# A change to a kernel

A Trainium2 kernel in Tile for eight cores. Each change is traced through the code before it is run; then its result is given, and at the end why.

## The reference

~~~python
import numpy as np
import jax
import jax.numpy as jnp
def _softmax(x, axis=-1):
    return jax.nn.softmax(x, axis=axis)
def _gelu(x):
    return jax.nn.gelu(x, approximate=True)
def _silu(x):
    return jax.nn.silu(x)
def _sigmoid(x):
    return jax.nn.sigmoid(x)
def _layernorm(x, axis=-1, eps=1e-05):
    m = jnp.mean(x, axis=axis, keepdims=True)
    v = jnp.var(x, axis=axis, keepdims=True)
    return (x - m) / jnp.sqrt(v + eps)
def _scatter_add(tgt, idx, src, axis=0):
    return tgt.at[idx].add(src)
def _segment_sum(src, seg, n):
    return jax.ops.segment_sum(src, seg, n)
kernel_name = 'mk_seq_preln_d1_jaxref_r8_9f2772'
def setup_float32(seed: int=0):
    np.random.seed(seed)
    _w = jnp.asarray
    def _L0_attn_setup():
        import jax, jax.numpy as jnp
        import numpy as np
        NUM_HEADS = 1
        LN_EPS = 1e-05
        key = jax.random.key(0)
        ks = jax.random.split(key, 4)
        B, L, D = (8, 512, 128)
        x = jax.random.normal(ks[0], (B, L, D), dtype=jnp.float32)
        qkv_w = jax.random.normal(ks[1], (3 * D, D), dtype=jnp.float32) * np.float32(np.sqrt(1.0 / D))
        qkv_b = jnp.zeros((3 * D,), dtype=jnp.float32)
        proj_w = jax.random.normal(ks[2], (D, D), dtype=jnp.float32) * np.float32(np.sqrt(1.0 / D))
        proj_b = jnp.zeros((D,), dtype=jnp.float32)
        return {'x': x, 'norm_w': jnp.ones((D,), dtype=jnp.float32), 'norm_b': jnp.zeros((D,), dtype=jnp.float32), 'qkv_w': qkv_w, 'qkv_b': qkv_b, 'proj_w': proj_w, 'proj_b': proj_b}
    _L0_attn_in = _L0_attn_setup()
    def _L0_ffn_setup():
        import jax, jax.numpy as jnp
        import numpy as np
        E, D, F = (8, 128, 512)
        B, S = (4, 256)
        def _layernorm(x, g, b, eps=1e-05):
            mu = jnp.mean(x, axis=-1, keepdims=True)
            var = jnp.var(x, axis=-1, keepdims=True)
            return (x - mu) * jax.lax.rsqrt(var + eps) * g + b
        key = jax.random.key(0)
        ks = jax.random.split(key, 5)
        return {'input_features': jax.random.normal(ks[0], (B, S, D), jnp.float32), 'centroids': jax.random.normal(ks[1], (E, D), jnp.float32) * 0.1, 'ln_g': jnp.ones((E, D), jnp.float32), 'ln_b': jnp.zeros((E, D), jnp.float32), 'w1': jax.random.normal(ks[2], (E, F, D), jnp.float32) * (1.0 / np.sqrt(D).astype(np.float32)), 'b1': jnp.zeros((E, F), jnp.float32), 'w2': jax.random.normal(ks[3], (E, D, F), jnp.float32) * (1.0 / np.sqrt(F).astype(np.float32)), 'b2': jnp.zeros((E, D), jnp.float32)}
    _L0_ffn_in = _L0_ffn_setup()
    _d = {'L0_attn_x': _L0_attn_in['x'], 'L0_attn_norm_w': _L0_attn_in['norm_w'], 'L0_attn_norm_b': _L0_attn_in['norm_b'], 'L0_attn_qkv_w': _L0_attn_in['qkv_w'], 'L0_attn_qkv_b': _L0_attn_in['qkv_b'], 'L0_attn_proj_w': _L0_attn_in['proj_w'], 'L0_attn_proj_b': _L0_attn_in['proj_b'], 'L0_ffn_centroids': _L0_ffn_in['centroids'], 'L0_ffn_ln_g': _L0_ffn_in['ln_g'], 'L0_ffn_ln_b': _L0_ffn_in['ln_b'], 'L0_ffn_w1': _L0_ffn_in['w1'], 'L0_ffn_b1': _L0_ffn_in['b1'], 'L0_ffn_w2': _L0_ffn_in['w2'], 'L0_ffn_b2': _L0_ffn_in['b2']}
    _x0 = _d['L0_attn_x']
    _d['L0_attn_x'] = jax.random.normal(jax.random.fold_in(jax.random.key(0), 1), (16, 256, 128), dtype=_x0.dtype)
    del _x0
    return _d
def reference_float32(L0_attn_x, L0_attn_norm_w, L0_attn_norm_b, L0_attn_qkv_w, L0_attn_qkv_b, L0_attn_proj_w, L0_attn_proj_b, L0_ffn_centroids, L0_ffn_ln_g, L0_ffn_ln_b, L0_ffn_w1, L0_ffn_b1, L0_ffn_w2, L0_ffn_b2):
    def _L0_attn_ref(x, norm_w, norm_b, qkv_w, qkv_b, proj_w, proj_b):
        import jax, jax.numpy as jnp
        import numpy as np
        NUM_HEADS = 1
        LN_EPS = 1e-05
        B, L, D = x.shape
        H = NUM_HEADS
        mu = jnp.mean(x, axis=-1, keepdims=True)
        var = jnp.mean(jnp.square(x - mu), axis=-1, keepdims=True)
        h = (x - mu) / jnp.sqrt(var + LN_EPS) * norm_w + norm_b
        qkv = h @ qkv_w.T + qkv_b
        qkv = qkv.reshape(B * H, L // H, 3, D)
        q, k, v = (qkv[..., 0, :], qkv[..., 1, :], qkv[..., 2, :])
        scale = np.float32(1.0 / np.sqrt(L // H))
        w = jax.nn.softmax(jnp.einsum('ncq,nck->nqk', q, k * scale), axis=2)
        a = jnp.einsum('nqk,nck->ncq', w, v)
        a = a.reshape(B, L, D)
        return a @ proj_w.T + proj_b + x
    def _L0_ffn_ref(input_features, centroids, ln_g, ln_b, w1, b1, w2, b2):
        import jax, jax.numpy as jnp
        import numpy as np
        E, D, F = (8, 128, 512)
        B, S = (4, 256)
        def _layernorm(x, g, b, eps=1e-05):
            mu = jnp.mean(x, axis=-1, keepdims=True)
            var = jnp.var(x, axis=-1, keepdims=True)
            return (x - mu) * jax.lax.rsqrt(var + eps) * g + b
        Bf, Sf, Df = input_features.shape
        x = input_features.reshape(-1, Df)
        aff = x @ centroids.T
        assign = jnp.argmax(aff, axis=1)
        order = jnp.argsort(assign)
        xs = x[order]
        es = assign[order]
        alpha = jax.nn.sigmoid(jnp.take_along_axis(aff[order], es[:, None], axis=1))
        nE = centroids.shape[0]
        y = jnp.zeros_like(xs)
        for e in range(nE):
            h = _layernorm(xs, ln_g[e], ln_b[e])
            h = jax.nn.relu(h @ w1[e].T + b1[e])
            ye = xs + h @ w2[e].T + b2[e]
            y = y + jnp.where((es == e)[:, None], ye, 0.0)
        out_sorted = alpha * y + (1.0 - alpha) * xs
        inv = jnp.argsort(order)
        return out_sorted[inv].reshape(Bf, Sf, Df)
    x = L0_attn_x
    x = x + _L0_attn_ref(_layernorm(x, axis=-1), L0_attn_norm_w, L0_attn_norm_b, L0_attn_qkv_w, L0_attn_qkv_b, L0_attn_proj_w, L0_attn_proj_b)
    x = x + _L0_ffn_ref(_layernorm(x, axis=-1), L0_ffn_centroids, L0_ffn_ln_g, L0_ffn_ln_b, L0_ffn_w1, L0_ffn_b1, L0_ffn_w2, L0_ffn_b2)
    return x
_drawn_inputs = setup_float32
def setup_float32(seed=0):
    import zlib
    import numpy as np
    out = dict(_drawn_inputs(seed))
    spreads = {'L0_attn_norm_w': (1.0, 0.2),
     'L0_attn_norm_b': (0.0, 0.1),
     'L0_attn_qkv_b': (0.0, 0.1),
     'L0_attn_proj_b': (0.0, 0.1),
     'L0_ffn_ln_g': (1.0, 0.2),
     'L0_ffn_ln_b': (0.0, 0.41),
     'L0_ffn_b1': (0.0, 0.422),
     'L0_ffn_b2': (0.0, 0.305)}
    factors = {}
    for name, (base, spread) in spreads.items():
        noise = np.random.default_rng([zlib.crc32(name.encode()), seed]).standard_normal(out[name].shape)
        drawn = base * np.exp(spread * noise) if base else spread * noise
        out[name] = jnp.asarray(drawn.astype(out[name].dtype))
    for name, factor in factors.items():
        out[name] = (out[name] * factor).astype(out[name].dtype)
    return out
def setup_inputs():
    return {k: jnp.asarray(v).astype(jnp.bfloat16) for k, v in setup_float32(0).items()}
def reference(**inputs):
    out = reference_float32(**{k: v.astype(jnp.float32) for k, v in inputs.items()})
    return jax.tree.map(lambda v: v.astype(jnp.bfloat16), out)
~~~

## The kernel

This version passes the check below.

~~~python
import math
import concourse.bass as bass
from concourse import mybir
from concourse.libnrt import PhysicalAddress
from concourse.replica_groups import get_dma_mask_from_physical, logical_to_physical_core_id
FP32 = mybir.dt.float32
BF16 = mybir.dt.bfloat16
FP16 = mybir.dt.float16
I16 = mybir.dt.int16
I32 = mybir.dt.int32
ACTF = mybir.ActivationFunctionType
ALU = mybir.AluOpType
AX = mybir.AxisListType
EPS = 1e-5
CAP = 64
ALLAX = ("core_a", "core_b", "hbm")
def input_shard_spec():
    return {
        "L0_attn_x": (ALLAX, None, None),
        "L0_ffn_ln_g": (ALLAX, None),
        "L0_ffn_ln_b": (ALLAX, None),
        "L0_ffn_w1": (ALLAX, None, None),
        "L0_ffn_b1": (ALLAX, None),
        "L0_ffn_w2": (ALLAX, None, None),
    }
def bf16(v):
    m, e = math.frexp(v)
    return math.ldexp(round(m * 256), e - 8)
def kernel(tc, ins, outs):
    nc = tc.nc
    out = outs[0]
    groups = [list(range(8))]
    x = ins["L0_attn_x"]
    ET = mybir.EngineType
    with (
        tc.sbuf_pool(name="sb", bufs=1) as sb,
        tc.psum_pool(name="ps", bufs=7) as ps,
        tc.psum_pool(name="psd", bufs=1) as psd,
        tc.manual_schedule(engines={ET.PE, ET.Activation, ET.DVE, ET.Pool}),
    ):
        def T(shape, dt, name):
            return sb.tile(shape, dt, name=name)
        def PS(dt=FP32):
            n = 512 if dt == FP32 else 1024
            return ps.tile([128, n], dt, name="ps", tag="ps")
        mm = nc.tensor.matmul
        tr = nc.tensor.transpose
        V, A, G = nc.vector, nc.scalar, nc.gpsimd
        xb = T([128, 4, 128], BF16, "xb")
        nc.sync.dma_start(
            out=xb[:].rearrange("p (n j) d -> p n j d", j=2),
            in_=x[:, :, :].rearrange("n (p j) d -> p n j d", j=2),
        )
        A.preload_act_table_set("natural_log_exp_and_others")
        wqkv = T([128, 3, 128], BF16, "wqkv")
        A.dma_start(out=wqkv[:], in_=ins["L0_attn_qkv_w"][:, :].rearrange("(c p) d -> p c d", p=128))
        def zeros(eng, t):
            eng.memset(t.bitcast(FP32), 0.0)
        def col(name, src, eng):
            t = T([128, 1], BF16, name)
            eng.dma_start(out=t[:], in_=src.rearrange("(p o) -> p o", o=1))
            return t
        def row0(name, src, n, eng):
            t = T([128, n], BF16, name)
            zeros(V, t[:])
            eng.dma_start(out=t[0:1, :], in_=src)
            return t
        nwc = col("nwc", ins["L0_attn_norm_w"][:], nc.sync)
        w1s = T([128, 4, 128], BF16, "w1s")
        A.dma_start(out=w1s[:], in_=ins["L0_ffn_w1"][0, :, :].rearrange("(p c) d -> p c d", c=4))
        nbc = col("nbc", ins["L0_attn_norm_b"][:], nc.sync)
        bqp = row0("bqp", ins["L0_attn_qkv_b"][:].rearrange("(o f) -> o f", o=1), 384, nc.sync)
        b1p = row0("b1p", ins["L0_ffn_b1"][:, :], 512, nc.sync)
        c8 = T([128, 128], BF16, "c8")
        zeros(V, c8[:])
        nc.sync.dma_start(out=c8[0:8, :], in_=ins["L0_ffn_centroids"][:, :])
        wp = T([128, 128], BF16, "wp")
        nc.sync.dma_start(out=wp[:], in_=ins["L0_attn_proj_w"][:, :])
        pbc = col("pbc", ins["L0_attn_proj_b"][:], nc.sync)
        w2s = T([128, 512], BF16, "w2s")
        nc.sync.dma_start(out=w2s[:], in_=ins["L0_ffn_w2"][0, :, :])
        b2q = T([128, 4, 128], BF16, "b2q")
        zeros(V, b2q[:])
        for i in range(4):
            nc.sync.dma_start(out=b2q[8 * i:8 * i + 8, i, :], in_=ins["L0_ffn_b2"][:, :])
        b2p = T([128, 1024], BF16, "b2p")
        ohT = T([128, 128], BF16, "ohT")
        ohs = T([128, 128], BF16, "ohs")
        ident = T([128, 128], BF16, "ident")
        zeros(G, ident[:])
        G.affine_select(out=ident[:], in_=ident[:], compare_op=ALU.not_equal, fill=1.0, base=0,
                        pattern=[[-1, 128]], channel_multiplier=1)
        idm = T([128, 128], FP16, "idm")
        zeros(G, idm[:])
        G.affine_select(out=idm[:], in_=idm[:], compare_op=ALU.not_equal, fill=1.0, base=-1,
                        pattern=[[-1, 128]], channel_multiplier=1)
        G.memset(idm[0:1, 0:127], -1.0)
        gc = col("gc", ins["L0_ffn_ln_g"][0, :], nc.gpsimd)
        lbc = col("lbc", ins["L0_ffn_ln_b"][0, :], nc.gpsimd)
        ones = T([128, 128], BF16, "ones")
        V.memset(ones[:], 1.0)
        e0 = T([128, 128], BF16, "e0")
        zeros(V, e0[:])
        V.memset(e0[0:1, :], 1.0)
        e127 = T([128, 128], BF16, "e127")
        zeros(V, e127[:])
        V.memset(e127[0:1, 127:128], 1.0)
        z = T([128, 4, 130], FP16, "z")
        V.memset(z[:, :, 128:129], 1.0)
        z2 = T([128, 4, 130], BF16, "z2")
        EPS2 = EPS * EPS / (1.0 + EPS)
        eps1 = T([128, 1], FP32, "eps1")
        V.memset(eps1[:], EPS)
        eps2 = T([128, 1], FP32, "eps2")
        V.memset(eps2[:], EPS2)
        mcap = T([128, 1], FP32, "mcap")
        V.memset(mcap[:], -float(CAP))
        epc = T([128, 1], BF16, "epc")
        root = (128 * EPS2) ** 0.5
        hi = bf16(root)
        V.memset(epc[:], 0.0)
        V.memset(epc[0:1, :], hi)
        V.memset(epc[32:33, :], bf16(root - hi))
        ex = T([128, 4, 1], FP32, "ex")
        V.memset(ex[:], -0.5)
        exh = T([128, 4, 1], FP32, "exh")
        V.memset(exh[:], 0.5)
        bpt = T([128, 128], FP16, "bpt")
        zeros(V, bpt[:])
        icm = T([128, 137], FP16, "icm")
        V.memset(icm[:, 136:137], 1.0 / 128)
        id16 = T([128, 128], FP16, "id16")
        utri = T([128, 128], BF16, "utri")
        off = T([128, 32], BF16, "off")
        iop = T([128, 4], FP32, "iop")
        iot = T([128, 8 * CAP], I16, "iot")
        res = [T([128, 4, 256], BF16, f"res{k}") for k in range(4)]
        def clear(k):
            zeros(G, res[k][:, 1 - k % 2:4, :])
        scr = psd.tile([128, 512], FP32, name="scr", tag="scr")
        def keep_busy(k):
            for _ in range(k):
                mm(scr[:, 0:128], ident[:], ident[:], start=True, stop=True)
        def power(out, in0, eps, exponent, name, eng=G):
            t = T(list(in0.shape), FP32, name)
            eng.tensor_scalar(out=t[:], in0=in0, scalar1=eps, scalar2=None, op0=ALU.add)
            G.tensor_tensor(out=out, in0=t[:], in1=exponent, op=ALU.pow)
        keep_busy(20)
        st = T([128, 4, 6], FP32, "st")
        mv = T([128, 4, 2], FP32, "mv")
        s12 = T([128, 4, 1], FP32, "s12")
        r12 = T([128, 4, 1], FP32, "r12")
        r1 = T([128, 4, 1], FP32, "r1")
        nwf = T([128, 2], FP32, "nwf")
        ba = T([128, 128], FP16, "ba")
        be = T([128, 128], BF16, "be")
        rho = T([128, 4, 1], FP32, "rho")
        def half(n):
            return slice(2 * n, 2 * n + 2)
        def norm(i):
            V.tensor_scalar(out=z[:, i, 0:128], in0=xb[:, i, :], scalar1=mv[:, i, 0:1],
                            scalar2=r12[:, i, :], op0=ALU.subtract, op1=ALU.mult)
        def stats(i):
            V.bn_stats(out=st[:, i, :], in_=xb[:, i, :])
        def aggr(i):
            V.bn_aggr(out=mv[:, i, :], in_=st[:, i, :])
        lv = T([128, 4, 1], FP32, "lv")
        lw = T([128, 4, 1], FP32, "lw")
        def root(out, in_, t, bias, exponent):
            A.activation(out=t, in_=in_, func=ACTF.Ln, bias=bias)
            A.activation(out=out, in_=t, func=ACTF.Exp, scale=exponent)
        def rstd(n):
            root(r12[:, half(n), :], mv[:, half(n), 1:2], lv[:, half(n), :], eps2[:], -0.5)
        stats(0)
        stats(1)
        aggr(0)
        aggr(1)
        rstd(0)
        stats(2)
        stats(3)
        aggr(2)
        aggr(3)
        G.tensor_copy(out=nwf[:, 0:1], in_=nwc[:])
        V.tensor_scalar(out=ba[:, 0:127], in0=idm[:, 0:127], scalar1=nwf[:, 0:1], scalar2=None, op0=ALU.mult)
        G.tensor_copy(out=ba[:, 127:128], in_=nbc[:])
        norm(0)
        norm(1)
        G.tensor_copy(out=nwf[:, 1:2], in_=gc[:])
        G.tensor_copy(out=be[:, 127:128], in_=lbc[:])
        G.tensor_scalar(out=be[:, 0:127], in0=idm[:, 0:127], scalar1=nwf[:, 1:2], scalar2=None, op0=ALU.mult)
        G.iota(iot[:], pattern=[[1, 8 * CAP]], base=0, channel_multiplier=0)
        clear(0)
        pt = PS(BF16)
        for c in range(3):
            tr(pt[:, c * 128:(c + 1) * 128], wqkv[:, c, :], ident[:])
        wT = T([128, 384], FP16, "wT")
        A.copy(out=wT[:, 0:256], in_=pt[:, 0:256])
        rstd(1)
        A.copy(out=wT[:, 256:384], in_=pt[:, 256:384])
        V.tensor_copy(out=id16[:], in_=ident[:])
        norm(2)
        norm(3)
        V.tensor_scalar(out=icm[:, 0:128], in0=id16[:], scalar1=-1.0 / 128, scalar2=None, op0=ALU.add)
        keep_busy(3)
        w1T = T([128, 512], BF16, "w1T")
        pq = PS()
        mm(pq[:, 0:256], e127[:], bqp[:, 0:256], start=True, stop=False)
        mm(pq[:, 0:256], ba[:], wT[:, 0:256], start=False, stop=True)
        wqk = T([128, 256], FP16, "wqk")
        wv = T([128, 128], FP16, "wv")
        g = T([128, 2, 128], FP16, "g")
        t1 = T([128, 2, 128], FP16, "t1")
        nmx = T([128, 2], FP32, "nmx")
        pr = T([128, 2, 128], FP16, "pr")
        sm = T([128, 2], FP32, "sm")
        wsend = T([128, 2, 512], BF16, "wsend")
        dg = T([128, 4, 128], FP16, "dg")
        zT = T([128, 512], FP16, "zT")
        wpa = T([128, 138], FP16, "wpa")
        cb = T([128, 8], FP16, "cb")
        pg = [PS(), PS()]
        def gram(n):
            for j in range(2):
                zi = z[:, 2 * n + j, 1:129]
                mm(pg[n][:, 0:128], zi, zi, start=j == 0, stop=j == 1)
        def score(n):
            mm(pg[n][:, 256:384], wqk[:, 0:128], t1[:, n, :], start=True, stop=True)
        def neg_max(n):
            V.tensor_reduce(out=nmx[:, n:n + 1], in_=pg[n][:, 256:384], axis=AX.X, op=ALU.max, negate=True)
        def expo(n):
            A.activation(out=pr[:, n, :], in_=pg[n][:, 256:384], func=ACTF.Exp,
                         bias=nmx[:, n:n + 1], scale=1.0, accum_out=sm[:, n:n + 1])
        wall = [T([128, 8, 512], BF16, f"wall{k}") for k in range(2)]
        weights = tc.collective(replica_groups=groups, shared_outs=[w[:] for w in wall], sems=2)
        cw = weights.__enter__()
        incs = []
        def send_weights(k):
            incs.append(cw.remote_dma_broadcast_einops(wall[k][:], wsend[:, k, :], remote_sem=cw.sems[k],
                                                       repeat="R p f -> S p R f"))
        A.copy(out=wqk[:], in_=pq[:, 0:256])
        gram(0)
        pt1 = [PS(BF16), PS(BF16)]
        for c in range(4):
            tr(pt1[c // 2][:, c % 2 * 128:(c % 2 + 1) * 128], w1s[:, c, :], ident[:])
        A.activation(out=g[:, 0, :], in_=pg[0][:, 0:128], func=ACTF.Copy, scale=1.0 / 16)
        A.copy(out=w1T[:, 0:256], in_=pt1[0][:, 0:256])
        pc = PS()
        mm(pc[:, 0:128], c8[:], ident[:], start=True, stop=True)
        ct = T([128, 8], FP16, "ct")
        pw1 = [PS(), PS()]
        for h in range(2):
            mm(pw1[h][:, 0:256], e127[:], b1p[:].rearrange("o (p c) -> o c p", c=4)[:, 2 * h:2 * h + 2, :],
               start=True, stop=False)
        mm(pg[0][:, 128:256], g[:, 0, :], wqk[:, 128:256], start=True, stop=True)
        gram(1)
        V.tensor_copy(out=ct[:], in_=pc[:, 0:8])
        V.tensor_copy(out=w1T[:, 256:512], in_=pt1[1][:, 0:256])
        A.copy(out=t1[:, 0, :], in_=pg[0][:, 128:256])
        root(r1[:], mv[:, :, 1:2], lw[:], eps1[:], -0.5)
        V.reciprocal(out=s12[:], in_=r12[:])
        mm(pc[:, 128:136], icm[:, 0:128], ct[:], start=True, stop=True)
        V.tensor_scalar(out=g[:, 1, :], in0=pg[1][:, 0:128], scalar1=1.0 / 16, scalar2=None, op0=ALU.mult)
        score(0)
        for h in range(2):
            mm(pw1[h][:, 0:256], be[:], w1T[:, h * 256:(h + 1) * 256], start=False, stop=True)
        mm(pg[1][:, 128:256], g[:, 1, :], wqk[:, 128:256], start=True, stop=True)
        neg_max(0)
        V.tensor_copy(out=icm[:, 128:136], in_=pc[:, 128:136])
        A.copy(out=t1[:, 1, :], in_=pg[1][:, 128:256])
        V.tensor_copy(out=wsend[:, 0, 0:256], in_=pw1[0][:, 0:256])
        A.copy(out=wsend[:, 0, 256:512], in_=pw1[1][:, 0:256])
        clear(3)
        send_weights(0)
        pp = PS()
        mm(pp[:, 0:137], wp[:], icm[:, 0:137], start=True, stop=True)
        mm(pp[:, 144:152], idm[:], icm[:, 128:136], start=True, stop=True)
        mm(pq[:, 256:384], bqp[:, 256:384], e127[:], start=True, stop=False)
        mm(pq[:, 256:384], wT[:, 256:384], ba[:], start=False, stop=True)
        score(1)
        V.scalar_tensor_tensor(out=rho[:], in0=r1[:], scalar=1.0, in1=s12[:], op0=ALU.add, op1=ALU.mult)
        expo(0)
        V.tensor_copy(out=wpa[:, 0:137], in_=pp[:, 0:137])
        neg_max(1)
        pz = PS(FP16)
        for i in range(4):
            tr(pz[:, i * 128:(i + 1) * 128], z[:, i, 1:129], id16[:])
        expo(1)
        V.tensor_copy(out=cb[:], in_=pp[:, 144:152])
        V.tensor_copy(out=bpt[:, 127:128], in_=pbc[:])
        A.copy(out=wv[:], in_=pq[:, 256:384])
        pt2 = PS(BF16)
        w2v = w2s[:].rearrange("d (p c) -> d c p", c=4)
        for c in range(4):
            tr(pt2[:, c * 128:(c + 1) * 128], w2v[:, c, :], ident[:])
        keep_busy(4)
        A.copy(out=zT[:], in_=pz[:, 0:512])
        wps = T([128, 2, 138], FP16, "wps")
        u = T([128, 2, 138], FP16, "u")
        m = T([128, 2, 138], FP16, "m")
        zc = T([128, 4, 8], FP32, "zc")
        pu = [PS(), PS()]
        def diag(i, eng):
            eng.tensor_scalar(out=dg[:, i, :], in0=id16[:], scalar1=rho[:, i, :], scalar2=None, op0=ALU.mult)
        for n in range(2):
            V.reciprocal(out=sm[:, n:n + 1], in_=sm[:, n:n + 1])
            V.tensor_scalar(out=wps[:, n, 0:137], in0=wpa[:, 0:137], scalar1=sm[:, n:n + 1], scalar2=None,
                            op0=ALU.mult)
            mm(pu[n][:, 0:137], pr[:, n, :], wps[:, n, 0:137], start=True, stop=True)
            keep_busy(2)
        pm = [PS(), PS()]
        for n in range(2):
            mm(pm[n][:, 0:137], bpt[:], icm[:, 0:137], start=True, stop=False)
        po = [PS(), PS()]
        pov = [p[:].rearrange("p (j f) -> p j f", j=2) for p in po]
        def own(n):
            for j in range(2):
                mm(pov[n][:, j, 128:129], ones[:], epc[:], start=j == 0, stop=False)
            for j in range(2):
                mm(pov[n][:, j, 0:128], dg[:, 2 * n + j, :], z[:, 2 * n + j, 0:128], start=False, stop=False)
        diag(0, G)
        diag(1, G)
        V.tensor_copy(out=u[:, 0, 0:137], in_=pu[0][:, 0:137])
        for i in range(4):
            mm(pp[:, 160 + 8 * i:168 + 8 * i], zT[:, i * 128:(i + 1) * 128], cb[:], start=True, stop=True)
        A.copy(out=u[:, 1, 0:137], in_=pu[1][:, 0:137])
        A.copy(out=wsend[:, 1, 0:256], in_=pt2[:, 0:256])
        diag(2, V)
        diag(3, V)
        for n in range(2):
            mm(pm[n][:, 0:137], wv[:], u[:, n, 0:137], start=False, stop=True)
            own(n)
        V.tensor_copy(out=m[:, 0, 0:137], in_=pm[0][:, 0:137])
        A.copy(out=m[:, 1, 0:137], in_=pm[1][:, 0:137])
        V.tensor_tensor(out=zc[:], in0=pp[:, 160:192].rearrange("p (i e) -> p i e", i=4),
                        in1=rho[:].to_broadcast([128, 4, 8]), op=ALU.mult)
        V.tensor_copy(out=wsend[:, 1, 256:512], in_=pt2[:, 256:512])
        G.affine_select(out=utri[:], in_=ones[:], compare_op=ALU.is_gt, fill=0.0, base=0,
                        pattern=[[1, 128]], channel_multiplier=-1)
        G.iota(off[:, 0:16].rearrange("p (j e) -> p j e", j=2), pattern=[[0, 2], [CAP, 8]], base=0,
               channel_multiplier=0, allow_small_or_imprecise_dtypes=True)
        G.iota(off[:, 16:32].rearrange("p (j k q) -> p j k q", j=2, q=2), pattern=[[0, 2], [2 * CAP, 4], [-CAP, 2]],
               base=CAP, channel_multiplier=0, allow_small_or_imprecise_dtypes=True)
        G.iota(iop[:], pattern=[[2 * CAP, 4]], base=0, channel_multiplier=1, allow_small_or_imprecise_dtypes=True)
        zeros(G, ohs[:])
        zeros(G, b2p[:])
        clear(1)
        clear(2)
        nc.sync.dma_start(out=b2p[127:128, :], in_=ins["L0_ffn_b2"][:, :].rearrange("(o e) d -> o (e d)", o=1))
        send_weights(1)
        for k in range(2):
            cw.wait_inc(cw.sems[k], incs[k], acquire=[wall[k][:]])
        weights.__exit__(None, None, None)
        pa = [PS(), PS()]
        pav = [p[:, 0:32].rearrange("p (j f) -> p j f", j=2) for p in pa]
        for n in range(2):
            for i in (2 * n, 2 * n + 1):
                mm(pav[n][:, i % 2, 0:9], zT[:, i * 128:(i + 1) * 128], m[:, n, 128:137], start=True, stop=True)
            for i in (2 * n, 2 * n + 1):
                mm(pov[n][:, i % 2, 0:128], zT[:, i * 128:(i + 1) * 128], m[:, n, 0:128], start=False, stop=i % 2 == 1)
        aff = T([128, 4, 8], FP32, "aff")
        mx = T([128, 4, 1], FP32, "mx")
        oh = T([128, 4, 8], BF16, "oh")
        sl = T([128, 4, 8], FP32, "sl")
        slot = T([128, 4, 1], FP32, "slot")
        slh = T([128, 4, 1], FP16, "slh")
        P = T([128, 4, 8 * CAP], BF16, "P")
        v2 = T([128, 4, 1], FP32, "v2")
        junk = T([128, 4, 130], BF16, "junk")
        m2 = T([128, 4, 1], FP32, "m2")
        sbc = T([128, 512], FP16, "sbc")
        cnt = T([128, 16], FP32, "cnt")
        for n in range(2):
            for i in (2 * n, 2 * n + 1):
                A.activation(out=junk[:, i, 0:129], in_=pov[n][:, i % 2, 0:129], func=ACTF.Square, scale=128 ** -0.5,
                             accum_out=v2[:, i, :])
            root(z2[:, half(n), 128:129], v2[:, half(n), :], lv[:, half(n), :], 0.0, 0.5)
        for n in range(2):
            A.copy(out=z2[:, half(n), 0:128], in_=pov[n][:, :, 0:128])
        def r_aff(n):
            V.tensor_tensor(out=aff[:, half(n), :], in0=pav[n][:, :, 0:8], in1=zc[:, half(n), :], op=ALU.add)
        def r_max(n):
            V.tensor_reduce(out=mx[:, half(n), :], in_=aff[:, half(n), :], axis=AX.X, op=ALU.max)
        def r_hot(n):
            V.tensor_tensor(out=oh[:, half(n), :], in0=aff[:, half(n), :],
                            in1=mx[:, half(n), :].to_broadcast([128, 2, 8]), op=ALU.is_equal)
            mm(pa[n][:, 64:80], e0[:], off[:, 16 * n:16 * n + 16], start=True, stop=False)
            mm(pa[n][:, 64:80], utri[:], oh[:, half(n), :].rearrange("p i e -> p (i e)"), start=False, stop=False)
            mm(pa[n][:, 72:80], ones[:], oh[:, 2 * n, :], start=False, stop=True)
        def r_mean(n):
            V.tensor_tensor(out=m2[:, half(n), :], in0=pav[n][:, :, 8:9], in1=mv[:, half(n), 0:1], op=ALU.add)
        def r_slot(n):
            for i in (2 * n, 2 * n + 1):
                V.scalar_tensor_tensor(out=sl[:, i, :], in0=pa[n][:, 64 + 8 * (i % 2):72 + 8 * (i % 2)], scalar=1.0,
                                       in1=oh[:, i, :], op0=ALU.mult, op1=ALU.mult, accum_out=slot[:, i, :])
        def perm(i):
            V.tensor_scalar(out=P[:, i, :], in0=iot[:], scalar1=slot[:, i, :], scalar2=None, op0=ALU.is_equal)
        yf = T([128, 4, 128], FP32, "yf")
        A.copy(out=yf[:, half(0), :], in_=pov[0][:, :, 0:128])
        cm = T([128, 2], FP32, "cm")
        r_aff(0)
        r_max(0)
        keep_busy(6)
        r_hot(0)
        r_aff(1)
        r_max(1)
        r_slot(0)
        keep_busy(3)
        r_hot(1)
        perm(0)
        ohv = oh[:].rearrange("p (n j) e -> p n j e", j=2)
        pk = pa[0][:, 96:112].rearrange("p (n e) -> p n e", n=2)
        mm(pk, ones[:], ohv[:, :, 0, :], start=True, stop=False)
        mm(pk, ones[:], ohv[:, :, 1, :], start=False, stop=True)
        perm(1)
        r_slot(1)
        A.copy(out=slh[:], in_=slot[:])
        A.copy(out=yf[:, half(1), :], in_=pov[1][:, :, 0:128])
        perm(2)
        perm(3)
        V.tensor_tensor(out=ohs[:, 0:32].rearrange("p (i e) -> p i e", i=4), in0=oh[:],
                        in1=z2[:, :, 128:129].to_broadcast([128, 4, 8]), op=ALU.mult)
        r_mean(0)
        r_mean(1)
        keep_busy(6)
        r2 = T([128, 4, 1], FP32, "r2")
        al = T([128, 4, 1], FP32, "al")
        r2p = T([128, 4, 1], FP32, "r2p")
        vs = T([128, 4, 1], FP32, "vs")
        power(r2[:], v2[:], EPS - EPS2, ex[:], "vr2", V)
        G.tensor_tensor(out=al[:], in0=mx[:], in1=r2[:], op=ALU.mult)
        G.tensor_scalar(out=r2p[:], in0=r2[:], scalar1=1.0, scalar2=None, op0=ALU.add)
        zgs = T([128, 8, 128], BF16, "zgs")
        zgv = zgs[:].rearrange("p (k q) (h s) -> p k q h s", q=2, h=2)
        pgz = [PS(), PS(), PS()]
        pb = PS()
        gv = [p[:].rearrange("p (k q s) -> p k q s", k=4, q=2) for p in pgz]
        for i in range(2):
            mm(pgz[0][:], z2[:, i, 1:129], P[:, i, :], start=i == 0, stop=i == 1)
        for i in range(4):
            mm(pb[:, i * 128:(i + 1) * 128], slh[:, i, :].to_broadcast([128, 128]), id16[:], start=True, stop=True)
        for i in range(2, 4):
            for h in range(2):
                mm(pgz[1 + h][:, 0:256], z2[:, i, 1:129],
                   P[:, i, :].rearrange("p (k q s) -> p k q s", k=4, q=2)[:, :, 1 - h, :], start=i == 2, stop=i == 3)
            if i == 2:
                ptb = PS(BF16)
                tr(ptb[:, 0:128], ohs[:], ident[:])
        for q in range(2):
            A.copy(out=zgv[:, :, q, q, :], in_=gv[0][:, :, q, :])
        A.copy(out=ohT[:], in_=ptb[:, 0:128])
        V.tensor_copy(out=sbc[:], in_=pb[:])
        for k in (0, 2):
            V.tensor_copy(out=zgv[:, k:k + 2, 0, 1, :],
                          in_=pgz[1][:, k * 64:k * 64 + 128].rearrange("p (k s) -> p k s", k=2))
        A.copy(out=zgv[:, :, 1, 0, :], in_=pgz[2][:, 0:256].rearrange("p (k s) -> p k s", k=4))
        PT = T([128, 4, 512], BF16, "PT")
        def ptile(k):
            V.tensor_scalar(out=PT[:, k, :], in0=sbc[:], scalar1=iop[:, k:k + 1], scalar2=None, op0=ALU.is_equal)
        base = T([128, 4, 128], FP32, "base")
        flag = T([128, 1], I32, "flag")
        hT = T([128, 8, 512], BF16, "hT")
        ys = T([128, 4, 2, 128], BF16, "ys")
        py = [None] * 8
        pf = [None] * 2
        ph1 = {}
        def up_part(e, n):
            if e not in ph1:
                ph1[e] = PS()
            h = (n + e) % 2
            for c in range(4):
                mm(ph1[e][:, c * 128 + h * CAP:c * 128 + (h + 1) * CAP], wall[0][:, e, c * 128:(c + 1) * 128],
                   zgs[:, e, h * CAP:(h + 1) * CAP], start=True, stop=True)
        def up(e):
            if e in ph1:
                ph = ph1[e]
                up_part(e, 1)
            else:
                ph = PS()
                for c in range(4):
                    mm(ph[:, c * 128:(c + 1) * 128], wall[0][:, e, c * 128:(c + 1) * 128], zgs[:, e, :],
                       start=True, stop=True)
            if e == 7:
                A.activation(out=hT[:, e, 0:256], in_=ph[:, 0:256], func=ACTF.Relu)
                V.tensor_scalar(out=hT[:, e, 256:512], in0=ph[:, 256:512], scalar1=0.0, scalar2=None, op0=ALU.max)
            elif e % 2 == 0:
                A.activation(out=hT[:, e, :], in_=ph[:], func=ACTF.Relu)
            else:
                V.tensor_scalar(out=hT[:, e, :], in0=ph[:], scalar1=0.0, scalar2=None, op0=ALU.max)
        def down(e):
            py[e] = PS()
            o = py[e][:, 0:128]
            for c in range(4):
                mm(o, hT[:, e, c * 128:(c + 1) * 128], wall[1][:, e, c * 128:(c + 1) * 128], start=c == 0, stop=c == 3)
        def yevac(k):
            lo, hi = slice(0, CAP), slice(CAP, 128)
            A.copy(out=ys[lo, k, 0, :], in_=py[2 * k][lo, 0:128])
            V.tensor_copy(out=ys[hi, k, 0, :], in_=py[2 * k + 1][hi, 0:128])
            A.copy(out=ys[hi, k, 1, :], in_=py[2 * k][hi, 0:128])
            V.tensor_copy(out=ys[lo, k, 1, :], in_=py[2 * k + 1][lo, 0:128])
        def scatter(k, n):
            for j in range(2):
                i = 2 * n + j
                mm(pf[n][:, j * 128:(j + 1) * 128], PT[:, k, i * 128:(i + 1) * 128], ys[:, k, n, :],
                   start=False, stop=(k == 3 and j == 1))
        lo, hi = slice(0, CAP), slice(CAP, 128)
        def gate():
            A.activation(out=al[:], in_=al[:], func=ACTF.Exp, scale=-1.0)
            G.tensor_scalar(out=al[:], in0=al[:], scalar1=1.0, scalar2=None, op0=ALU.add)
            G.tensor_tensor(out=vs[:], in0=al[:], in1=v2[:], op=ALU.mult)
            G.tensor_tensor(out=vs[:], in0=al[:], in1=vs[:], op=ALU.mult)
            G.tensor_tensor(out=al[:], in0=vs[:], in1=ex[:], op=ALU.pow)
        for e in (0, 2, 1):
            up_part(e, 0)
        up(0)
        gate()
        for i in range(4):
            G.tensor_scalar(out=base[:, i, :], in0=yf[:, i, :], scalar1=r2p[:, i, :], scalar2=m2[:, i, :],
                            op0=ALU.mult, op1=ALU.add)
        up(1)
        up(2)
        pf[0], pf[1] = psd.tile([128, 512], FP32, name="pf0", tag="scr"), PS()
        for i in range(4):
            mm(pf[i // 2][:, i % 2 * 128:(i % 2 + 1) * 128], ohT[:], b2q[:, i, :], start=i % 2 == 0, stop=False)
        up(3)
        ptile(0)
        up(4)
        down(0)
        down(1)
        yevac(0)
        A.activation(out=cnt[:], in_=pa[0][:, 96:112], func=ACTF.Identity, accum_out=cm[:, 1:2])
        A.activation(out=cnt[:], in_=pa[0][:, 96:112], func=ACTF.Relu, bias=mcap[:], accum_out=cm[:, 0:1])
        ptile(1)
        up(5)
        down(2)
        up(6)
        down(3)
        scatter(0, 0)
        yevac(1)
        V.scalar_tensor_tensor(out=flag[:], in0=cm[:, 1:2], scalar=-512.0, in1=cm[:, 0:1], op0=ALU.add, op1=ALU.add)
        ptile(2)
        up(7)
        down(4)
        scatter(0, 1)
        down(5)
        scatter(1, 0)
        yevac(2)
        ptile(3)
        many = nc.values_load(flag[0:1, 0:1], engines=(ET.PE, ET.Activation, ET.DVE))
        down(6)
        down(7)
        scatter(1, 1)
        scatter(2, 0)
        scatter(2, 1)
        A.copy(out=ys[lo, 3, 0, :], in_=py[6][lo, 0:128])
        A.copy(out=ys[hi, 3, 1, :], in_=py[6][hi, 0:128])
        V.tensor_copy(out=ys[hi, 3, 0, :], in_=py[7][hi, 0:128])
        scatter(3, 0)
        A.copy(out=ys[lo, 3, 1, :], in_=py[7][lo, 0:128])
        scatter(3, 1)
        z2T = T([128, 512], BF16, "z2T")
        hd = T([128, 4, 512], BF16, "hd")
        wgt = T([128, 8], FP32, "wgt")
        ohd = T([128, 4, 8], FP32, "ohd")
        with tc.If(many > 0):
            V.tensor_scalar(out=wgt[:], in0=off[:, 0:8], scalar1=-1.0, scalar2=8.0 * CAP, op0=ALU.mult, op1=ALU.add)
            for i in range(4):
                V.tensor_tensor(out=ohd[:, i, :], in0=oh[:, i, :], in1=wgt[:], op=ALU.mult)
            V.tensor_reduce(out=mx[:], in_=ohd[:], axis=AX.X, op=ALU.max)
            V.tensor_tensor(out=ohd[:], in0=ohd[:], in1=mx[:].to_broadcast([128, 4, 8]), op=ALU.is_equal)
            V.tensor_tensor(out=ohd[:], in0=ohd[:], in1=al[:].to_broadcast([128, 4, 8]), op=ALU.mult)
            V.memset(al[:], 0.0)
            pT = PS(BF16)
            for i in range(4):
                tr(pT[:, i * 128:(i + 1) * 128], z2[:, i, 1:129], ident[:])
            A.copy(out=z2T[:], in_=pT[:, 0:512])
            ph = [PS(), PS()]
            pd = PS()
            for e in range(8):
                for c in range(4):
                    mm(ph[c % 2][:], wall[0][:, e, c * 128:(c + 1) * 128], z2T[:], start=True, stop=True)
                    A.activation(out=hd[:, c, :], in_=ph[c % 2][:], func=ACTF.Relu)
                for i in range(4):
                    tok = slice(i * 128, (i + 1) * 128)
                    mm(pd[:, tok], z2T[:, tok], b2p[:, e * 128:(e + 1) * 128], start=True, stop=False)
                    for c in range(4):
                        mm(pd[:, tok], hd[:, c, tok], wall[1][:, e, c * 128:(c + 1) * 128], start=False, stop=c == 3)
                for i in range(4):
                    V.scalar_tensor_tensor(out=base[:, i, :], in0=pd[:, i * 128:(i + 1) * 128],
                                           scalar=ohd[:, i, e:e + 1], in1=base[:, i, :], op0=ALU.mult, op1=ALU.add)
        fin = [T([128, 2, 128], BF16, f"fin{n}") for n in range(2)]
        for i in range(4):
            V.scalar_tensor_tensor(out=fin[i // 2][:, i % 2, :], in0=pf[i // 2][:, i % 2 * 128:(i % 2 + 1) * 128],
                                   scalar=al[:, i, :], in1=base[:, i, :], op0=ALU.mult, op1=ALU.add)
        ov = out[:, :, :].rearrange("(r n) (p j) d -> p r n (j d)", r=8, j=2)
        src = [fin[n][:].rearrange("p i d -> p (i d)") for n in range(2)]
        with tc.collective(replica_groups=groups, shared_outs=[r[:] for r in res], sems=4) as cc2:
            send_to_rank0(tc, cc2, res, src)
        for n in range(2):
            nc.scalar.dma_start(out=ov[:, 0, n, :], in_=src[n])
            nc.sync.dma_start(out=ov[:, 1:4, n, :], in_=res[2 * n][:, 1:4, :])
            nc.sync.dma_start(out=ov[:, 4:8, n, :], in_=res[2 * n + 1][:])
def send_to_rank0(tc, cc, res, src):
    for arm in tc.SwitchCoreId([mybir.EngineType.Pool], n=128):
        rank = arm.logical % 8
        first = arm.logical - rank
        node = getattr(arm, "node_id_4", 0)
        p0 = logical_to_physical_core_id(first, node)
        if rank == 0:
            total = [0, 0]
            for r in range(1, 8):
                pr = logical_to_physical_core_id(first + r, node)
                total[r // 4] += bin(get_dma_mask_from_physical(pr, p0)).count("1")
            cc.wait_entry_barrier(synchronizes=[r[:] for r in res])
            for k in range(4):
                cc.wait_inc(cc.sems[k], total[k % 2], acquire=[res[k][:]])
        else:
            mask = get_dma_mask_from_physical(arm.pa.phys, p0)
            pa = PhysicalAddress.from_phys(p0)
            for n in range(2):
                k = 2 * n + rank // 4
                cc.remote_dma(res[k][:, rank % 4, :], src[n], remote_sem=cc.sems[k], pid=pa.pnc, routing_id=pa.rid,
                              dma_engine_mask=mask)
~~~

## The check

Each version is built for the chip and then run in the instruction-level simulator with its race detector on. The run must end, and the outputs must be finite and agree with the reference within bounds. A version can fail by a data race, a semaphore race, a deadlock, NaN or inf, wrong values, a read of memory that it has not written, or a refusal by the build. The simulator fills memory that was never written with NaN and refuses most reads of bytes that still belong to an earlier tile. Tile gives a tile its slot at its first write; tiles of one tag take their slots in the order in which the code first writes them, while other ready work may be reordered; a deadlock over slots is found when the kernel is built. The race detector takes semaphore waits and drains, with what follows from them, as order. Queue order serves between TensorE's matmuls and transposes, except in the row-tile case below; on another engine it does not order a compute instruction's write after an earlier compute instruction's read, whatever the distance. It also counts as data races, when nothing orders them, two engines on one PSUM bank and 32-partition quadrant, reads included; two matmuls from different row tiles of one tiling mode into one bank and quadrant; and two Pool instructions in which different Q7 cores both read or both write the same 16 partitions, the cores being counted from each operand's start partition. A wait on an engine's compute instruction covers its earlier compute instructions. Most reads of SBUF or PSUM bytes last written under another tensor's name are refused, padding included.

## Change 1, to the kernel above

~~~diff
--- before.py
+++ after.py
@@ -189,7 +189,6 @@
         G.tensor_copy(out=be[:, 127:128], in_=lbc[:])
         G.tensor_scalar(out=be[:, 0:127], in0=idm[:, 0:127], scalar1=nwf[:, 1:2], scalar2=None, op0=ALU.mult)
         G.iota(iot[:], pattern=[[1, 8 * CAP]], base=0, channel_multiplier=0)
-        clear(0)
         pt = PS(BF16)
         for c in range(3):
             tr(pt[:, c * 128:(c + 1) * 128], wqkv[:, c, :], ident[:])
@@ -216,7 +215,6 @@
         wsend = T([128, 2, 512], BF16, "wsend")
         dg = T([128, 4, 128], FP16, "dg")
         zT = T([128, 512], FP16, "zT")
-        wpa = T([128, 138], FP16, "wpa")
         cb = T([128, 8], FP16, "cb")
         pg = [PS(), PS()]
         def gram(n):
@@ -244,6 +242,7 @@
             tr(pt1[c // 2][:, c % 2 * 128:(c % 2 + 1) * 128], w1s[:, c, :], ident[:])
         A.activation(out=g[:, 0, :], in_=pg[0][:, 0:128], func=ACTF.Copy, scale=1.0 / 16)
         A.copy(out=w1T[:, 0:256], in_=pt1[0][:, 0:256])
+        A.activation(out=lw[:], in_=mv[:, :, 1:2], func=ACTF.Ln, bias=eps1[:])
         pc = PS()
         mm(pc[:, 0:128], c8[:], ident[:], start=True, stop=True)
         ct = T([128, 8], FP16, "ct")
@@ -256,107 +255,113 @@
         V.tensor_copy(out=ct[:], in_=pc[:, 0:8])
         V.tensor_copy(out=w1T[:, 256:512], in_=pt1[1][:, 0:256])
         A.copy(out=t1[:, 0, :], in_=pg[0][:, 128:256])
-        root(r1[:], mv[:, :, 1:2], lw[:], eps1[:], -0.5)
+        A.activation(out=r1[:], in_=lw[:], func=ACTF.Exp, scale=-0.5)
+        mm(pc[:, 128:136], icm[:, 0:128], ct[:], start=True, stop=True)
         V.reciprocal(out=s12[:], in_=r12[:])
-        mm(pc[:, 128:136], icm[:, 0:128], ct[:], start=True, stop=True)
         V.tensor_scalar(out=g[:, 1, :], in0=pg[1][:, 0:128], scalar1=1.0 / 16, scalar2=None, op0=ALU.mult)
-        score(0)
         for h in range(2):
             mm(pw1[h][:, 0:256], be[:], w1T[:, h * 256:(h + 1) * 256], start=False, stop=True)
+        score(0)
         mm(pg[1][:, 128:256], g[:, 1, :], wqk[:, 128:256], start=True, stop=True)
+        for h in range(2):
+            A.copy(out=wsend[:, 0, h * 256:(h + 1) * 256], in_=pw1[h][:, 0:256])
+        V.scalar_tensor_tensor(out=rho[:], in0=r1[:], scalar=1.0, in1=s12[:], op0=ALU.add, op1=ALU.mult)
+        V.tensor_copy(out=icm[:, 128:136], in_=pc[:, 128:136])
         neg_max(0)
-        V.tensor_copy(out=icm[:, 128:136], in_=pc[:, 128:136])
-        A.copy(out=t1[:, 1, :], in_=pg[1][:, 128:256])
-        V.tensor_copy(out=wsend[:, 0, 0:256], in_=pw1[0][:, 0:256])
-        A.copy(out=wsend[:, 0, 256:512], in_=pw1[1][:, 0:256])
-        clear(3)
+        V.tensor_copy(out=t1[:, 1, :], in_=pg[1][:, 128:256])
+        G.tensor_copy(out=bpt[:, 127:128], in_=pbc[:])
         send_weights(0)
+        def diag(i, eng):
+            eng.tensor_scalar(out=dg[:, i, :], in0=id16[:], scalar1=rho[:, i, :], scalar2=None, op0=ALU.mult)
+        diag(0, G)
+        diag(1, G)
+        pz = PS(FP16)
+        for i in range(4):
+            tr(pz[:, i * 128:(i + 1) * 128], z[:, i, 1:129], id16[:])
         pp = PS()
         mm(pp[:, 0:137], wp[:], icm[:, 0:137], start=True, stop=True)
         mm(pp[:, 144:152], idm[:], icm[:, 128:136], start=True, stop=True)
+        score(1)
         mm(pq[:, 256:384], bqp[:, 256:384], e127[:], start=True, stop=False)
         mm(pq[:, 256:384], wT[:, 256:384], ba[:], start=False, stop=True)
-        score(1)
-        V.scalar_tensor_tensor(out=rho[:], in0=r1[:], scalar=1.0, in1=s12[:], op0=ALU.add, op1=ALU.mult)
         expo(0)
-        V.tensor_copy(out=wpa[:, 0:137], in_=pp[:, 0:137])
+        V.tensor_copy(out=cb[:], in_=pp[:, 144:152])
         neg_max(1)
-        pz = PS(FP16)
-        for i in range(4):
-            tr(pz[:, i * 128:(i + 1) * 128], z[:, i, 1:129], id16[:])
-        expo(1)
-        V.tensor_copy(out=cb[:], in_=pp[:, 144:152])
-        V.tensor_copy(out=bpt[:, 127:128], in_=pbc[:])
         A.copy(out=wv[:], in_=pq[:, 256:384])
         pt2 = PS(BF16)
         w2v = w2s[:].rearrange("d (p c) -> d c p", c=4)
         for c in range(4):
             tr(pt2[:, c * 128:(c + 1) * 128], w2v[:, c, :], ident[:])
         keep_busy(4)
-        A.copy(out=zT[:], in_=pz[:, 0:512])
+        expo(1)
         wps = T([128, 2, 138], FP16, "wps")
         u = T([128, 2, 138], FP16, "u")
         m = T([128, 2, 138], FP16, "m")
         zc = T([128, 4, 8], FP32, "zc")
         pu = [PS(), PS()]
-        def diag(i, eng):
-            eng.tensor_scalar(out=dg[:, i, :], in0=id16[:], scalar1=rho[:, i, :], scalar2=None, op0=ALU.mult)
-        for n in range(2):
-            V.reciprocal(out=sm[:, n:n + 1], in_=sm[:, n:n + 1])
-            V.tensor_scalar(out=wps[:, n, 0:137], in0=wpa[:, 0:137], scalar1=sm[:, n:n + 1], scalar2=None,
-                            op0=ALU.mult)
-            mm(pu[n][:, 0:137], pr[:, n, :], wps[:, n, 0:137], start=True, stop=True)
-            keep_busy(2)
         pm = [PS(), PS()]
-        for n in range(2):
-            mm(pm[n][:, 0:137], bpt[:], icm[:, 0:137], start=True, stop=False)
         po = [PS(), PS()]
         pov = [p[:].rearrange("p (j f) -> p j f", j=2) for p in po]
         def own(n):
             for j in range(2):
                 mm(pov[n][:, j, 128:129], ones[:], epc[:], start=j == 0, stop=False)
-            for j in range(2):
-                mm(pov[n][:, j, 0:128], dg[:, 2 * n + j, :], z[:, 2 * n + j, 0:128], start=False, stop=False)
-        diag(0, G)
-        diag(1, G)
-        V.tensor_copy(out=u[:, 0, 0:137], in_=pu[0][:, 0:137])
-        for i in range(4):
-            mm(pp[:, 160 + 8 * i:168 + 8 * i], zT[:, i * 128:(i + 1) * 128], cb[:], start=True, stop=True)
+                i = 2 * n + j
+                mm(pov[n][:, j, 0:128], zT[:, i * 128:(i + 1) * 128], dg[:, i, :], start=False, stop=False)
+        def attend(n):
+            V.reciprocal(out=sm[:, n:n + 1], in_=sm[:, n:n + 1])
+            V.tensor_scalar(out=wps[:, n, 0:137], in0=pp[:, 0:137], scalar1=sm[:, n:n + 1], scalar2=None,
+                            op0=ALU.mult)
+            mm(pu[n][:, 0:137], pr[:, n, :], wps[:, n, 0:137], start=True, stop=True)
+        def scores8(n):
+            for i in (2 * n, 2 * n + 1):
+                mm(pp[:, 160 + 8 * i:168 + 8 * i], zT[:, i * 128:(i + 1) * 128], cb[:], start=True, stop=True)
+            V.tensor_tensor(out=zc[:, half(n), :],
+                            in0=pp[:, 160 + 16 * n:176 + 16 * n].rearrange("p (i e) -> p i e", i=2),
+                            in1=rho[:, half(n), :].to_broadcast([128, 2, 8]), op=ALU.mult)
+        def mix(n):
+            mm(pm[n][:, 0:137], wv[:], u[:, n, 0:137], start=False, stop=True)
+        attend(0)
+        for n in range(2):
+            mm(pm[n][:, 0:137], bpt[:], icm[:, 0:137], start=True, stop=False)
+        keep_busy(2)
+        diag(2, V)
+        A.copy(out=zT[:, 0:256], in_=pz[:, 0:256])
+        A.copy(out=u[:, 0, 0:137], in_=pu[0][:, 0:137])
+        A.copy(out=zT[:, 256:512], in_=pz[:, 256:512])
+        attend(1)
+        own(0)
+        mix(0)
+        diag(3, V)
         A.copy(out=u[:, 1, 0:137], in_=pu[1][:, 0:137])
+        V.tensor_copy(out=m[:, 0, 0:137], in_=pm[0][:, 0:137])
+        scores8(0)
+        own(1)
+        pa = [PS(), PS()]
+        pav = [p[:, 0:32].rearrange("p (j f) -> p j f", j=2) for p in pa]
+        def affinity(n):
+            for i in (2 * n, 2 * n + 1):
+                mm(pav[n][:, i % 2, 0:9], zT[:, i * 128:(i + 1) * 128], m[:, n, 128:137], start=True, stop=True)
+        def stream(n):
+            for i in (2 * n, 2 * n + 1):
+                mm(pov[n][:, i % 2, 0:128], zT[:, i * 128:(i + 1) * 128], m[:, n, 0:128], start=False, stop=i % 2 == 1)
+        affinity(0)
+        mix(1)
         A.copy(out=wsend[:, 1, 0:256], in_=pt2[:, 0:256])
-        diag(2, V)
-        diag(3, V)
-        for n in range(2):
-            mm(pm[n][:, 0:137], wv[:], u[:, n, 0:137], start=False, stop=True)
-            own(n)
-        V.tensor_copy(out=m[:, 0, 0:137], in_=pm[0][:, 0:137])
         A.copy(out=m[:, 1, 0:137], in_=pm[1][:, 0:137])
-        V.tensor_tensor(out=zc[:], in0=pp[:, 160:192].rearrange("p (i e) -> p i e", i=4),
-                        in1=rho[:].to_broadcast([128, 4, 8]), op=ALU.mult)
         V.tensor_copy(out=wsend[:, 1, 256:512], in_=pt2[:, 256:512])
+        stream(0)
+        scores8(1)
+        affinity(1)
+        stream(1)
         G.affine_select(out=utri[:], in_=ones[:], compare_op=ALU.is_gt, fill=0.0, base=0,
                         pattern=[[1, 128]], channel_multiplier=-1)
         G.iota(off[:, 0:16].rearrange("p (j e) -> p j e", j=2), pattern=[[0, 2], [CAP, 8]], base=0,
                channel_multiplier=0, allow_small_or_imprecise_dtypes=True)
         G.iota(off[:, 16:32].rearrange("p (j k q) -> p j k q", j=2, q=2), pattern=[[0, 2], [2 * CAP, 4], [-CAP, 2]],
                base=CAP, channel_multiplier=0, allow_small_or_imprecise_dtypes=True)
+        send_weights(1)
         G.iota(iop[:], pattern=[[2 * CAP, 4]], base=0, channel_multiplier=1, allow_small_or_imprecise_dtypes=True)
         zeros(G, ohs[:])
-        zeros(G, b2p[:])
-        clear(1)
-        clear(2)
-        nc.sync.dma_start(out=b2p[127:128, :], in_=ins["L0_ffn_b2"][:, :].rearrange("(o e) d -> o (e d)", o=1))
-        send_weights(1)
-        for k in range(2):
-            cw.wait_inc(cw.sems[k], incs[k], acquire=[wall[k][:]])
-        weights.__exit__(None, None, None)
-        pa = [PS(), PS()]
-        pav = [p[:, 0:32].rearrange("p (j f) -> p j f", j=2) for p in pa]
-        for n in range(2):
-            for i in (2 * n, 2 * n + 1):
-                mm(pav[n][:, i % 2, 0:9], zT[:, i * 128:(i + 1) * 128], m[:, n, 128:137], start=True, stop=True)
-            for i in (2 * n, 2 * n + 1):
-                mm(pov[n][:, i % 2, 0:128], zT[:, i * 128:(i + 1) * 128], m[:, n, 0:128], start=False, stop=i % 2 == 1)
         aff = T([128, 4, 8], FP32, "aff")
         mx = T([128, 4, 1], FP32, "mx")
         oh = T([128, 4, 8], BF16, "oh")
@@ -369,13 +374,28 @@
         m2 = T([128, 4, 1], FP32, "m2")
         sbc = T([128, 512], FP16, "sbc")
         cnt = T([128, 16], FP32, "cnt")
-        for n in range(2):
+        yf = T([128, 4, 128], FP32, "yf")
+        def squares(n):
             for i in (2 * n, 2 * n + 1):
                 A.activation(out=junk[:, i, 0:129], in_=pov[n][:, i % 2, 0:129], func=ACTF.Square, scale=128 ** -0.5,
                              accum_out=v2[:, i, :])
-            root(z2[:, half(n), 128:129], v2[:, half(n), :], lv[:, half(n), :], 0.0, 0.5)
+        def features(n):
+            A.copy(out=z2[:, half(n), 0:128], in_=pov[n][:, :, 0:128])
+        features(0)
+        squares(0)
+        G.tensor_tensor(out=z2[:, half(0), 128:129], in0=v2[:, half(0), :], in1=exh[:, half(0), :], op=ALU.pow)
+        zeros(G, b2p[:])
+        features(1)
+        squares(1)
+        root(z2[:, half(1), 128:129], v2[:, half(1), :], lv[:, half(1), :], 0.0, 0.5)
         for n in range(2):
-            A.copy(out=z2[:, half(n), 0:128], in_=pov[n][:, :, 0:128])
+            A.copy(out=yf[:, half(n), :], in_=pov[n][:, :, 0:128])
+        for k in range(4):
+            clear(k)
+        nc.sync.dma_start(out=b2p[127:128, :], in_=ins["L0_ffn_b2"][:, :].rearrange("(o e) d -> o (e d)", o=1))
+        for k in range(2):
+            cw.wait_inc(cw.sems[k], incs[k], acquire=[wall[k][:]])
+        weights.__exit__(None, None, None)
         def r_aff(n):
             V.tensor_tensor(out=aff[:, half(n), :], in0=pav[n][:, :, 0:8], in1=zc[:, half(n), :], op=ALU.add)
         def r_max(n):
@@ -394,18 +414,18 @@
                                        in1=oh[:, i, :], op0=ALU.mult, op1=ALU.mult, accum_out=slot[:, i, :])
         def perm(i):
             V.tensor_scalar(out=P[:, i, :], in0=iot[:], scalar1=slot[:, i, :], scalar2=None, op0=ALU.is_equal)
-        yf = T([128, 4, 128], FP32, "yf")
-        A.copy(out=yf[:, half(0), :], in_=pov[0][:, :, 0:128])
         cm = T([128, 2], FP32, "cm")
         r_aff(0)
         r_max(0)
         keep_busy(6)
         r_hot(0)
+        r_mean(0)
         r_aff(1)
         r_max(1)
         r_slot(0)
         keep_busy(3)
         r_hot(1)
+        r_mean(1)
         perm(0)
         ohv = oh[:].rearrange("p (n j) e -> p n j e", j=2)
         pk = pa[0][:, 96:112].rearrange("p (n e) -> p n e", n=2)
@@ -413,20 +433,17 @@
         mm(pk, ones[:], ohv[:, :, 1, :], start=False, stop=True)
         perm(1)
         r_slot(1)
-        A.copy(out=slh[:], in_=slot[:])
-        A.copy(out=yf[:, half(1), :], in_=pov[1][:, :, 0:128])
+        V.tensor_copy(out=slh[:], in_=slot[:])
         perm(2)
         perm(3)
         V.tensor_tensor(out=ohs[:, 0:32].rearrange("p (i e) -> p i e", i=4), in0=oh[:],
                         in1=z2[:, :, 128:129].to_broadcast([128, 4, 8]), op=ALU.mult)
-        r_mean(0)
-        r_mean(1)
-        keep_busy(6)
+        keep_busy(4)
         r2 = T([128, 4, 1], FP32, "r2")
         al = T([128, 4, 1], FP32, "al")
         r2p = T([128, 4, 1], FP32, "r2p")
         vs = T([128, 4, 1], FP32, "vs")
-        power(r2[:], v2[:], EPS - EPS2, ex[:], "vr2", V)
+        power(r2[:], v2[:], EPS - EPS2, ex[:], "vr2")
         G.tensor_tensor(out=al[:], in0=mx[:], in1=r2[:], op=ALU.mult)
         G.tensor_scalar(out=r2p[:], in0=r2[:], scalar1=1.0, scalar2=None, op0=ALU.add)
         zgs = T([128, 8, 128], BF16, "zgs")
@@ -545,7 +562,6 @@
         scatter(1, 0)
         yevac(2)
         ptile(3)
-        many = nc.values_load(flag[0:1, 0:1], engines=(ET.PE, ET.Activation, ET.DVE))
         down(6)
         down(7)
         scatter(1, 1)
@@ -554,8 +570,9 @@
         A.copy(out=ys[lo, 3, 0, :], in_=py[6][lo, 0:128])
         A.copy(out=ys[hi, 3, 1, :], in_=py[6][hi, 0:128])
         V.tensor_copy(out=ys[hi, 3, 0, :], in_=py[7][hi, 0:128])
+        A.copy(out=ys[lo, 3, 1, :], in_=py[7][lo, 0:128])
+        many = nc.values_load(flag[0:1, 0:1], engines=(ET.PE, ET.Activation, ET.DVE))
         scatter(3, 0)
-        A.copy(out=ys[lo, 3, 1, :], in_=py[7][lo, 0:128])
         scatter(3, 1)
         z2T = T([128, 512], BF16, "z2T")
         hd = T([128, 4, 512], BF16, "hd")
~~~

### Trace

1. The diff, in order.
- `clear(0)` and the tile `wpa` are dropped.
- `root(r1...)` is split into an `A.activation` Ln to `lw` and an Exp to `r1`, placed apart on the Activation queue.
- PE order: `mm(pc[:, 128:136]...)` and the `be` matmuls move ahead of `score(0)`. Both `wsend[:, 0, ...]` copies go to A, `t1[:, 1, :]` to V, and the `bpt` column to G.
- `diag(0, G)`, `diag(1, G)`, `pz` and its transposes move before `pp`; `score(1)` moves before the `pq[:, 256:384]` pair.
- `wps` reads `pp[:, 0:137]` in PSUM instead of `wpa`.
- `own(n)` takes new matmul operands: `zT` block and `dg[:, i, :]`.
- `attend`, `scores8`, `mix`, `affinity`, `stream` interleave the two batches; `zc` is made in halves; `pa` is written earlier.
- `send_weights(1)` moves before `iop`; the waits and all four `clear(k)` move after `squares`/`features`; `z2[:, 0:2, 128:129]` comes from a Pool `pow` with `exh`; `yf` moves up.
- `r_mean` moves up, `slh` goes to V, the add in `power` goes to Pool, `values_load` moves down, one `ys` copy moves up.

2. Does `lw` read ready data? `A.activation(out=lw[:], in_=mv[:, :, 1:2], func=ACTF.Ln, bias=eps1[:])` follows all four `aggr` calls and the memset of `eps1`. `r1` is then Exp of -0.5 of that, 1/sqrt(var+EPS), as before. `rho` = (r1 + 1) * s12 comes after both in V order. These are the same numbers as before.

3. Do the seven slots of tag `ps` suffice in the new order? `pt`, `pq`, `pg[0]`, `pt1[0]`, `pt1[1]`, `pc`, `pw1[0]` fill seven. `pw1[1]` takes the slot of `pt`, whose last read (`wT[:, 256:384]`) is earlier. `pg[1]` takes that of `pt1[0]`, read by the earlier `w1T[:, 0:256]` copy. Before `pz`, both `pw1`, `pc` and `pt1[1]` have had their last readers issued, so `pq`, `pg[0]`, `pg[1]`, `pz`, `pp` make five.

4. After `expo(0)`, `wv` and `expo(1)`, the live set is `pz`, `pp`, `pt2`. Then `pu[0]`, `pm[0]`, `pm[1]` make six. The copies to `zT` and `u[:, 0]` retire `pz` and `pu[0]` before `pu[1]` is written, so five are live. `po[0]` makes six. `u[:, 1]` and `m[:, 0]` retire `pu[1]` and `pm[0]`. `po[1]` and `pa[0]` bring the set to `pp`, `pt2`, `pm[1]`, `po[0]`, `po[1]`, `pa[0]`, six. `pt2`, `pm[1]` and `pp` have their last reads before `affinity(1)` writes `pa[1]`. No write needs a slot whose reader stands later in the code.

5. Can the engine queues block one another? PE reaches `own(0)`, which needs `zT[:, 0:256]` (A) and `dg` 0 and 1 (Pool). Pool's diags stand behind `send_weights(0)`, which needs the `wsend` copies on A, which need the `be` matmuls; those are earlier on PE. `own(1)` needs `zT[:, 256:512]` and `dg` 2 and 3, all issued before. `mix(1)` needs `u[:, 1]`, which needs `attend(1)`, earlier on PE. No cycle appears.

6. The new operand `in0=pp[:, 0:137]` is one PSUM input on VectorE, beside a [P, 1] scalar. The Trainium skill's PSUM page allows at most one tensor input from PSUM and does not count pointer scalars, so this is legal. The later `scores8` writes to `pp` touch columns 160 to 191 of the same bank; both sides are accesses of one tile, which Tile orders by bank. `start=True` there clears bits, not data, so the second read of columns 0 to 136 in `attend(1)` still finds its values.

7. Accumulation in `pov[n]`: column 128 of j=0 with `start=True` clears the bank's bits, then all others run with `start=False`. Now the order is (j=0: 128:129, 0:128), (j=1: 128:129, 0:128). Each first touch overwrites, and `stream(n)` adds after. The flags hold.

8. What does the new product in `own` compute? The old line was `mm(pov[n][:, j, 0:128], dg[:, 2 * n + j, :], z[:, 2 * n + j, 0:128], ...)`. A matmul gives lhsT.T @ rhs, as the Trainium skill's TensorE page states. With `dg` = diag(rho over tokens), out[t, f] = rho[t] * z[t, f]: the token's own stream, scaled by its own factor.

9. The new line is `mm(pov[n][:, j, 0:128], zT[:, i * 128:(i + 1) * 128], dg[:, i, :], ...)`. `zT` comes from `tr(pz[...], z[:, i, 1:129], id16[:])`, so zT[k, t] = z[t, k+1]; row 127 is the constant column 128, set to 1.0. `dg[k, f]` = id16[k, f] * rho[k, i], because `diag` is unchanged and its `scalar1=rho[:, i, :]` is per partition. So out[t, f] = z[t, f+1] * rho[f].

10. By hand, i = 0. For t = 5, f = 0, the result is z[5, 1] * rho[0] where z[5, 0] * rho[5] is due. For f = 63 it is z[5, 64] * rho[63]. For f = 127 it is 1.0 * rho[127] where z[5, 127] * rho[5] is due. Feature 0 never enters. Does another line undo the shift or the scale?

11. `stream(n)` adds `zT` times `m[:, n, 0:128]`. `m` comes from `wv`, `u` and `bpt` with `icm`, whose columns 0 to 127 are centred features in place, unchanged in content. So column f of `pov` still stands for feature f there. `features`, `squares` and `yf` read `pov` as features 0:128, and `base` takes `yf[:, i, :]` unpermuted. The output residual is `fin` = `pf` * `al` + `base`. Nothing shifts back. `zc`, by contrast, is still made from unscaled `zT` with per-token `rho`, so routing scores no longer match the stored stream either.

12. How large is the error? `rho` is roughly 1 + sigma, near 2, for every token, so the term is dominant. Replacing z[t, f] by its neighbour z[t, f+1], an independent normal draw, gives errors of the size of the signal. All values stay finite: `v2` is a positive mean square plus the `epc` term, so Ln and the -0.5 power are defined.

13. The remaining places, briefly. `exh` is set by memset before Pool reads it, and `v2` for half 0 is written by A before the Pool `pow`. `b2p` is zeroed before its row 127 is loaded, and its only PE readers are in the `If`. The four `clear(k)` write `res` before `cc2` opens, and `wait_entry_barrier(synchronizes=...)` covers `res`. `wall` is still awaited before `up_part`. `flag` is written by V before the later `values_load`. The Pool add in `power` is on SBUF tiles. No race or unwritten read turns up.

14. Weighing: ordering, slots and legality close. The certain fault is the operand swap in `own`: the per-token diagonal now scales features, and the `1:129` slice shifts them by one, on every core and schedule. The run is expected to end with finite outputs far from the reference.

Verdict before the run: it gives wrong values (chance of passing: 3 in 100).

### Result

The version gave wrong values.

~~~text
AssertionError: relative error 1.371949e+00 > 2e-2
assert 1.3719490376319003 < 0.02
~~~

## Trying a fix

Steps 9 and 10 found this fault: the relative error 1.371949e+00, against the bound 2e-2, comes from the product of `zT` and `dg` in `own`. The repair must scale each token's unshifted features by that token's `rho`; only `dg` as stationary operand supplies that.

~~~diff
--- before.py
+++ after.py
@@ -307,5 +307,5 @@
                 mm(pov[n][:, j, 128:129], ones[:], epc[:], start=j == 0, stop=False)
                 i = 2 * n + j
-                mm(pov[n][:, j, 0:128], zT[:, i * 128:(i + 1) * 128], dg[:, i, :], start=False, stop=False)
+                mm(pov[n][:, j, 0:128], dg[:, i, :], z[:, i, 0:128], start=False, stop=False)
         def attend(n):
             V.reciprocal(out=sm[:, n:n + 1], in_=sm[:, n:n + 1])
~~~

With `dg[:, i, :]` as lhsT, `pov` again receives rho[t] * z[t, f], aligned with `stream`, `features` and `yf`. Output columns, flags and PSUM slots stay as they are, `z` and `dg` are both FP16, and `own` no longer waits for `zT`. The remaining risk is a second numerical fault behind the large error, in the half-wise `zc` or the Pool power; both recompute the old values, so passing is likely. Chance of passing: 93 in 100.

The patched version passed the check.

The patch cures the fault: the check now passes, so the other reordered lines passed in this setting too, though no chip ran it. It adds no wait and gives up only the swapped operands. The try's "only `dg` as stationary operand supplies that" is too strong: `id16` as stationary operand with a copy of `z[:, i, 0:128]` already scaled by `rho` gives the same product up to rounding, at the cost of that copy.

## Why change 1 failed

The Trainium skill's TensorE page gives the rule: a matmul computes lhsT.T @ rhs. A diagonal lhsT scales the rows of the product, here tokens; a diagonal rhs scales its columns, here features. Before the change, `dg` as lhsT and the slice `0:128` of `z` kept both the scale and the feature numbering. The arithmetic is the kernel's own, so a chip would return the same wrong output (not run).

The trace in hindsight. The trace's forecast was right, and the pass of the patched version bears it out. Steps 8, 9 and 11 decided it: the old product, the new one, and no later line that undoes the shift. The slot counts of steps 3 and 4 (seven, five, six, five, six, six) recount correctly, and the patch leaves them alone.

Step 1 has one false item: `mm(pc[:, 128:136], ...)` stood ahead of `score(0)` before the change too, so of the two only the `be` matmuls moved ahead of it. Step 2's "in V order" holds for `s12` alone, since `r1` is written on the Activation queue. Step 6 gives a misplaced reason: the read in `attend(1)` stands before both `scores8` calls, so no `start=True` write of theirs falls between the two reads of `pp`; its conclusion holds. None of these slips bears on the verdict.

The failing run had already reached the comparison, which settled the build and slot doubts for that version; the passing run settles them for the patched one. The mismatch that step 11 notes between `zc` and the stored stream came from the same swap and went with it.

To carry over. When a diagonal-scaling matmul has its operands exchanged, write out out[t, f] from lhsT.T @ rhs and check that the scale still follows the axis it was built for and that any offset slice such as `1:129` still lands on the columns its readers expect.
